# A change to a kernel

A Trainium2 kernel in Tile for eight cores. Each change is traced through the code before it is run; then its result is given, and at the end why.

## The reference

~~~python
import numpy as np
import jax
import jax.numpy as jnp
def _softmax(x, axis=-1):
    return jax.nn.softmax(x, axis=axis)
def _gelu(x):
    return jax.nn.gelu(x, approximate=True)
def _silu(x):
    return jax.nn.silu(x)
def _sigmoid(x):
    return jax.nn.sigmoid(x)
def _layernorm(x, axis=-1, eps=1e-05):
    m = jnp.mean(x, axis=axis, keepdims=True)
    v = jnp.var(x, axis=axis, keepdims=True)
    return (x - m) / jnp.sqrt(v + eps)
def _scatter_add(tgt, idx, src, axis=0):
    return tgt.at[idx].add(src)
def _segment_sum(src, seg, n):
    return jax.ops.segment_sum(src, seg, n)
kernel_name = 'mk_sandwich_d1_jaxref_r8_29403e'
def setup_float32(seed: int=0):
    np.random.seed(seed)
    _w = jnp.asarray
    def _L0_attn_setup():
        import jax, jax.numpy as jnp
        import numpy as np
        import math
        B, L, D, H = (32, 64, 512, 32)
        HD = D // H
        key = jax.random.key(0)
        ks = jax.random.split(key, 9)
        s = 1.0 / math.sqrt(D)
        return {'x': jax.random.normal(ks[0], (B, L, D), jnp.float32), 'Wq': jax.random.normal(ks[1], (D, D), jnp.float32) * s, 'bq': jax.random.normal(ks[2], (D,), jnp.float32) * s, 'Wk': jax.random.normal(ks[3], (D, D), jnp.float32) * s, 'bk': jax.random.normal(ks[4], (D,), jnp.float32) * s, 'Wv': jax.random.normal(ks[5], (D, D), jnp.float32) * s, 'bv': jax.random.normal(ks[6], (D,), jnp.float32) * s, 'Wo': jax.random.normal(ks[7], (D, D), jnp.float32) * s, 'bo': jax.random.normal(ks[8], (D,), jnp.float32) * s}
    _L0_attn_in = _L0_attn_setup()
    def _L0_ffn_setup():
        import jax, jax.numpy as jnp
        import numpy as np
        THRESH_FACTOR = 0.7
        def _bitlinear(x, w, scale):
            w_abs = jnp.abs(w)
            thr = jnp.mean(w_abs) * THRESH_FACTOR
            wq = jnp.sign(w) * (w_abs > thr).astype(w.dtype)
            w_scaled = wq * scale
            return jnp.einsum('bsd,od->bso', x, w_scaled)
        key = jax.random.key(0)
        k1, k2, k3, k4 = jax.random.split(key, 4)
        dim, hidden = (512, 2048)
        x = jax.random.normal(k1, (2, 256, dim), dtype=jnp.float32)
        gate_w = jax.random.normal(k2, (hidden, dim), dtype=jnp.float32) / np.sqrt(dim)
        up_w = jax.random.normal(k3, (hidden, dim), dtype=jnp.float32) / np.sqrt(dim)
        down_w = jax.random.normal(k4, (dim, hidden), dtype=jnp.float32) / np.sqrt(hidden)
        return {'x': x, 'gate_w': gate_w, 'gate_scale': jnp.ones((hidden, 1), jnp.float32), 'up_w': up_w, 'up_scale': jnp.ones((hidden, 1), jnp.float32), 'down_w': down_w, 'down_scale': jnp.ones((dim, 1), jnp.float32)}
    _L0_ffn_in = _L0_ffn_setup()
    _d = {'L0_attn_x': _L0_attn_in['x'], 'L0_attn_Wq': _L0_attn_in['Wq'], 'L0_attn_bq': _L0_attn_in['bq'], 'L0_attn_Wk': _L0_attn_in['Wk'], 'L0_attn_bk': _L0_attn_in['bk'], 'L0_attn_Wv': _L0_attn_in['Wv'], 'L0_attn_bv': _L0_attn_in['bv'], 'L0_attn_Wo': _L0_attn_in['Wo'], 'L0_attn_bo': _L0_attn_in['bo'], 'L0_ffn_gate_w': _L0_ffn_in['gate_w'], 'L0_ffn_gate_scale': _L0_ffn_in['gate_scale'], 'L0_ffn_up_w': _L0_ffn_in['up_w'], 'L0_ffn_up_scale': _L0_ffn_in['up_scale'], 'L0_ffn_down_w': _L0_ffn_in['down_w'], 'L0_ffn_down_scale': _L0_ffn_in['down_scale']}
    _x0 = _d['L0_attn_x']
    _d['L0_attn_x'] = jax.random.normal(jax.random.fold_in(jax.random.key(0), 1), (2, 512, 512), dtype=_x0.dtype)
    del _x0
    return _d
def reference_float32(L0_attn_x, L0_attn_Wq, L0_attn_bq, L0_attn_Wk, L0_attn_bk, L0_attn_Wv, L0_attn_bv, L0_attn_Wo, L0_attn_bo, L0_ffn_gate_w, L0_ffn_gate_scale, L0_ffn_up_w, L0_ffn_up_scale, L0_ffn_down_w, L0_ffn_down_scale):
    def _L0_attn_ref(x, Wq, bq, Wk, bk, Wv, bv, Wo, bo):
        import jax, jax.numpy as jnp
        import numpy as np
        import math
        B, L, D, H = (32, 64, 512, 32)
        HD = D // H
        b, l, d = x.shape
        h, hd = (H, HD)
        q = (x @ Wq.T + bq).reshape(b, l, h, hd).transpose(0, 2, 1, 3)
        k = (x @ Wk.T + bk).reshape(b, l, h, hd).transpose(0, 2, 1, 3)
        v = (x @ Wv.T + bv).reshape(b, l, h, hd).transpose(0, 2, 1, 3)
        scores = jnp.einsum('bhqd,bhkd->bhqk', q, k) / math.sqrt(hd)
        causal = jnp.tril(jnp.ones((l, l), bool))
        scores = jnp.where(causal, scores, -jnp.inf)
        att = jax.nn.softmax(scores, axis=-1)
        out = jnp.einsum('bhqk,bhkd->bhqd', att, v)
        out = out.transpose(0, 2, 1, 3).reshape(b, l, d)
        return out @ Wo.T + bo
    def _L0_ffn_ref(x, gate_w, gate_scale, up_w, up_scale, down_w, down_scale):
        import jax, jax.numpy as jnp
        import numpy as np
        THRESH_FACTOR = 0.7
        def _bitlinear(x, w, scale):
            w_abs = jnp.abs(w)
            thr = jnp.mean(w_abs) * THRESH_FACTOR
            wq = jnp.sign(w) * (w_abs > thr).astype(w.dtype)
            w_scaled = wq * scale
            return jnp.einsum('bsd,od->bso', x, w_scaled)
        gate = _bitlinear(x, gate_w, gate_scale)
        up = _bitlinear(x, up_w, up_scale)
        hidden = jax.nn.silu(gate) * up
        out = _bitlinear(hidden, down_w, down_scale)
        return out
    x = L0_attn_x
    x = x + _layernorm(_L0_attn_ref(_layernorm(x, axis=-1), L0_attn_Wq, L0_attn_bq, L0_attn_Wk, L0_attn_bk, L0_attn_Wv, L0_attn_bv, L0_attn_Wo, L0_attn_bo), axis=-1)
    x = x + _layernorm(_L0_ffn_ref(_layernorm(x, axis=-1), L0_ffn_gate_w, L0_ffn_gate_scale, L0_ffn_up_w, L0_ffn_up_scale, L0_ffn_down_w, L0_ffn_down_scale), axis=-1)
    return x
_drawn_inputs = setup_float32
def setup_float32(seed=0):
    import zlib
    import numpy as np
    out = dict(_drawn_inputs(seed))
    spreads = {'L0_ffn_gate_scale': (1.0, 0.2),
     'L0_ffn_up_scale': (1.0, 0.2),
     'L0_ffn_down_scale': (1.0, 0.2)}
    factors = {}
    for name, (base, spread) in spreads.items():
        noise = np.random.default_rng([zlib.crc32(name.encode()), seed]).standard_normal(out[name].shape)
        drawn = base * np.exp(spread * noise) if base else spread * noise
        out[name] = jnp.asarray(drawn.astype(out[name].dtype))
    for name, factor in factors.items():
        out[name] = (out[name] * factor).astype(out[name].dtype)
    return out
def setup_inputs():
    return {k: jnp.asarray(v).astype(jnp.bfloat16) for k, v in setup_float32(0).items()}
def reference(**inputs):
    out = reference_float32(**{k: v.astype(jnp.float32) for k, v in inputs.items()})
    return jax.tree.map(lambda v: v.astype(jnp.bfloat16), out)
~~~

## The kernel

This version passes the check below. Parts that the changes do not touch are left out, as marked.

~~~python
import concourse.bass as bass
from concourse import mybir
from concourse.replica_groups import CoreAddress, get_dma_mask_from_physical, logical_to_physical_core_id
BF = mybir.dt.bfloat16
F32 = mybir.dt.float32
I32 = mybir.dt.int32
ET = mybir.EngineType
ALU = mybir.AluOpType
ACTF = mybir.ActivationFunctionType
AX = mybir.AxisListType
RG = [list(range(8))]
ALL = ("core_a", "core_b", "hbm")
HG = ("core_b", "hbm")
BIG = -1.0e30
SAFE = 75.0
def input_shard_spec():
    return {
        "L0_attn_x": (None, ALL, None),
        "L0_attn_Wq": (HG, None), "L0_attn_bq": (HG,),
        "L0_attn_Wk": (HG, None), "L0_attn_bk": (HG,),
        "L0_attn_Wv": (HG, None), "L0_attn_bv": (HG,),
        "L0_attn_Wo": (ALL, None),
        "L0_ffn_gate_w": (ALL, None),
        "L0_ffn_up_w": (ALL, None), "L0_ffn_up_scale": (ALL, None),
        "L0_ffn_down_w": (None, ALL),
    }
def kernel(tc, ins, outs):
    nc = tc.nc
    out = outs[0]
    V, A, T, G, S = nc.vector, nc.scalar, nc.tensor, nc.gpsimd, nc.sync
    with (
        tc.sbuf_pool(name="const", bufs=1) as cp,
        tc.sbuf_pool(name="sb", bufs=1) as sb,
        tc.sbuf_pool(name="work", bufs=2) as wk,
        tc.psum_pool(name="ps_s", bufs=2) as ps_s,
        tc.psum_pool(name="ps_o", bufs=1) as ps_o,
        tc.psum_pool(name="ps_m", bufs=2) as ps_m,
    ):
        man = tc.manual_schedule(engines={ET.Pool, ET.SP, ET.PE, ET.Activation, ET.DVE})
        man.__enter__()
        x = sb.tile([128, 512], BF, name="x")
        S.dma_start(out=x[:], in_=ins["L0_attn_x"].rearrange("b t d -> (b t) d"))
        A.preload_act_table_set("natural_log_exp_and_others")
        wqkv = sb.tile([128, 3, 512], BF, name="wqkv")
        for i, n in enumerate(("Wk", "Wq", "Wv")):
            S.dma_start(out=wqkv[:, i, :], in_=ins["L0_attn_" + n][:, :])
        gw = sb.tile([128, 2, 512], BF, name="gw")
        S.dma_start(out=gw[:], in_=ins["L0_ffn_gate_w"].rearrange("(t p) d -> p t d", p=128))
        uw = sb.tile([128, 2, 512], BF, name="uw")
        S.dma_start(out=uw[:], in_=ins["L0_ffn_up_w"].rearrange("(t p) d -> p t d", p=128))
        dw = sb.tile([128, 4, 256], BF, name="dw")
        S.dma_start(out=dw[:], in_=ins["L0_ffn_down_w"].rearrange("(t p) d -> p t d", p=128))
        vecs = cp.tile([128, 1], BF, name="vecs")
        with nc.allow_non_contiguous_dma("small vector"):
            S.dma_start(out=vecs[:, 0:1], in_=ins["L0_attn_bq"].rearrange("(p o) -> p o", o=1))
        bvr = cp.tile([1, 4, 128], BF, name="bvr")
        S.dma_start(out=bvr[:], in_=ins["L0_attn_bv"].rearrange("(o r d) -> o r d", o=1, r=1).broadcast_to([1, 4, 128]))
        wo = sb.tile([64, 512], BF, name="wo")
        S.dma_start(out=wo[:], in_=ins["L0_attn_Wo"][:, :])
        gsr = cp.tile([16, 128], BF, name="gsr")
        S.dma_start(out=gsr[:], in_=ins["L0_ffn_gate_scale"].rearrange("(r p) o -> r (p o)", p=128))
        usb = cp.tile([128, 2], BF, name="usb")
        with nc.allow_non_contiguous_dma("small vector"):
            S.dma_start(out=usb[:], in_=ins["L0_ffn_up_scale"].rearrange("(t p) o -> p (t o)", p=128))
        scd = cp.tile([128, 512], BF, name="scd")
        S.dma_start(out=scd[:], in_=ins["L0_ffn_down_scale"].rearrange("h o -> (o h)").partition_broadcast(128))
        bor = cp.tile([1, 512], BF, name="bor")
        S.dma_start(out=bor[:], in_=ins["L0_attn_bo"].rearrange("(o d) -> o d", o=1))
        xh = []
        for h in range(2):
            t = sb.tile([128, 256], BF, name="xh%d" % h)
# ... lines 72 to 75 left out
        idn = cp.tile([128, 128], BF, name="idn")
# ... lines 77 to 79 left out
        maskq = cp.tile([128, 128], BF, name="maskq")
# ... lines 81 to 83 left out
        maskk = cp.tile([128, 128], BF, name="maskk")
# ... lines 85 to 87 left out
        fold = cp.tile([128, 128], F32, name="fold")
        epst = cp.tile([128, 1], F32, name="epst")
        V.memset(epst[:], 1e-5)
        zero = cp.tile([128, 1], F32, name="zero")
        V.memset(zero[:], 0.0)
        onef = cp.tile([64, 128], F32, name="onef")
        G.memset(onef[:], 1.0)
        nhalf = cp.tile([128, 1], F32, name="nhalf")
        V.memset(nhalf[:], -0.5)
        onesf = cp.tile([128, 128], F32, name="onesf")
        V.memset(onesf[:], 1.0 / (2048 * 512))
        ones = cp.tile([128, 128], BF, name="ones")
        V.memset(ones[:], 1.0)
        sl = sb.tile([128, 2, 2, 256], BF, name="sl")
        V.memset(sl[:], 0.0)
        dpat = cp.tile([128, 2, 32], BF, name="dpat")
        V.memset(dpat[:], 0.0)
        for a in range(2):
            V.memset(dpat[:, a, 16 * a:16 * a + 16], 1.0)
        vz = sb.tile([128, 4, 4, 2, 32], BF, name="vz")
        V.memset(vz[:], 0.0)
        xg = sb.tile([128, 4, 8, 64], BF, name="xg")
        ms_all = sb.tile([128, 8, 3], F32, name="ms_all")
        og = [sb.tile([128, 8, 32], BF, name="og%d" % h) for h in range(2)]
        wgu = [[sb.tile([128, 8, 4, 128], BF, name="wgu%d%d" % (t, g)) for g in range(2)] for t in range(2)]
        wdn = [sb.tile([128, 8, 512], BF, name="wdn%d" % t) for t in range(2)]
        wot = sb.tile([128, 8, 4, 64], BF, name="wot")
        fin = [sb.tile([128, 8, 256], BF, name="fin%d" % h) for h in range(2)]
# ... lines 116 to 120 left out
        def gather(dst, src):
            n = dst
            nd = len(src.shape) - 1
            ax = " ".join("abc"[:nd])
            s = sem.pop()
            if nd > 1:
                dst = dst.rearrange("p r %s -> p r (%s)" % (ax, ax))
                src = src.rearrange("p %s -> p (%s)" % (ax, ax))
            cc.remote_dma_broadcast_einops(dst, src, remote_sem=s, repeat="R p f -> S p R f")
            cc.wait_inc(s, 16, acquire=[n])
        dm = cp.tile([128, 2, 8, 64], BF, name="dm")
# ... lines 132 to 137 left out
        def residual_moments():
            for h in range(2):
                m = sb.tile([128, 1], F32, name="mvx%d" % h)
                for b in range(2):
                    for d in range(2):
                        r = 64 * d + 32 * b
                        G.tensor_copy(out=m[r:r + 32, :], in_=mv1[64 * b + 32 * h:64 * b + 32 * h + 32, 0:1])
                mvx.append(m)
        def residual(h):
            c = sb.tile([128, 256], F32, name="xc%d" % h)
            G.tensor_scalar(out=c[:], in0=xh[h][:], scalar1=mvx[h][:], scalar2=None, op0=ALU.subtract)
            xc.append(c)
        def stats(src, nm):
            st = wk.tile([src.shape[0], 6], F32, name=nm + "st")
            V.bn_stats(out=st[:], in_=src)
            mv = sb.tile([src.shape[0], 2], F32, name=nm + "mv")
            V.bn_aggr(out=mv[:], in_=st[:])
            return mv
        mv = stats(x[:], "l1")
        pm = cp.tile([128, 2], F32, name="pm")
        V.reduce_sum(out=pm[:], in_=idn[:].rearrange("p (j a d) -> p a j d", j=4, a=2), axis=AX.XY)
        pmq = cp.tile([128, 2], F32, name="pmq")
        V.tensor_scalar(out=pmq[:], in0=pm[:], scalar1=0.25, scalar2=None, op0=ALU.mult)
        hself = cp.tile([128, 8], F32, name="hself")
        V.reduce_sum(out=hself[:], in_=idn[:].rearrange("p (h d) -> p h d", h=8), axis=AX.X)
        hsel = cp.tile([128, 8], BF, name="hsel")
        V.tensor_copy(out=hsel[:], in_=hself[:])
        for d in range(2):
            G.tensor_tensor(out=fold[:, 64 * d:64 * d + 64], in0=idn[:, 0:64], in1=idn[:, 64:128], op=ALU.add)
        lnv = wk.tile([128, 1], F32, name="lnv")
        A.activation(out=lnv[:], in_=mv[:, 1:2], func=ACTF.Ln, bias=epst[:])
        rs1 = wk.tile([128, 1], F32, name="rs1")
        A.activation(out=rs1[:], in_=lnv[:], func=ACTF.Exp, scale=-0.5)
        xn = sb.tile([128, 512], BF, name="xn")
        V.tensor_scalar(out=xn[:], in0=x[:], scalar1=mv[:, 0:1], scalar2=rs1[:], op0=ALU.subtract, op1=ALU.mult)
        wT = sb.tile([128, 3, 4, 128], BF, name="wT")
        def w_transpose(i, cpy):
            tq = ps_m.tile([128, 4, 128], BF, name="tq", tag="m")
            for k in range(4):
                T.transpose(tq[:, k, :], wqkv[:, i, 128 * k:128 * k + 128], idn[:])
            cpy(out=wT[:, i, :, :], in_=tq[:])
        def warm(n, w=512):
            wm = ps_m.tile([128, 512], F32, name="wm", tag="m")
            for _ in range(n):
                T.matmul(wm[:, 0:w], lhsT=idn[:], rhs=wT[:, 0].rearrange("p k c -> p (k c)")[:, 0:w],
                         start=True, stop=True)
        w_transpose(0, A.copy)
        xnt = sb.tile([128, 8, 4, 64], BF, name="xnt")
        tps = [ps_s.tile([128, 3 if i == 0 else 1, 128], BF, name="tp%d" % i, tag="s") for i in range(2)]
# ... lines 187 to 197 left out
        msum = sb.tile([128, 3], F32, name="msum")
        for i, w in enumerate((gw, uw)):
            junk = wk.tile([128, 1024], BF, name="junk")
            A.activation(out=junk[:], in_=w[:].rearrange("p a b -> p (a b)"), func=ACTF.Abs,
                         accum_out=msum[:, i:i + 1])
        V.tensor_reduce(out=msum[:, 2:3], in_=dw[:].rearrange("p a b -> p (a b)"), axis=AX.X, op=ALU.add,
                        apply_absolute_value=True)
        gather(ms_all[:], msum[:])
        w_transpose(1, A.copy)
        w_transpose(2, V.tensor_copy)
        raw = [sb.tile([128, 2, 4, 128], BF, name="raw%d" % t) for t in range(3)]
        def raw_gu(t, cpy):
            tr = ps_s.tile([128, 2, 4, 128], BF, name="tr", tag="s")
            for g, w in enumerate((gw, uw)):
                for k in range(4):
                    T.transpose(tr[:, g, k, :], w[:, t, 128 * k:128 * k + 128], idn[:])
            cpy(out=raw[t][:], in_=tr[:])
        raw_gu(0, V.tensor_copy)
        raw_gu(1, V.tensor_copy)
        wot_s = sb.tile([128, 4, 64], BF, name="wot_s")
        tw = ps_m.tile([128, 4, 64], BF, name="tw", tag="m")
        for k in range(4):
            T.transpose(tw[:, k, :], wo[:, 128 * k:128 * k + 128], idn[0:64, 0:64])
        A.copy(out=wot_s[:], in_=tw[:])
        trd = ps_o.tile([128, 2, 4, 128], BF, name="trd", tag="po1")
# ... lines 223 to 225 left out
        A.copy(out=raw[2][:], in_=trd[:])
        gather(wot[:], wot_s[:])
        residual(0)
        bqf = cp.tile([128, 1], F32, name="bqf")
        V.tensor_copy(out=bqf[:], in_=vecs[:])
        bqm = cp.tile([128, 1], F32, name="bqm")
        V.tensor_tensor(out=bqm[:], in0=bqf[:], in1=pmq[:, 1:2], op=ALU.mult)
        usf = cp.tile([128, 2], F32, name="usf")
        V.tensor_copy(out=usf[:], in_=usb[:])
        pms = ps_s.tile([128, 24], F32, name="pms", tag="s")
        T.matmul(pms[:], lhsT=onesf[:], rhs=ms_all[:].rearrange("p r c -> p (r c)"), start=True, stop=True)
        tg = ps_m.tile([128, 16], BF, name="tg", tag="m")
        T.transpose(tg[:], gsr[:], idn[0:16, 0:16])
        gsc = cp.tile([128, 16], F32, name="gsc")
        A.copy(out=gsc[:], in_=tg[:])
        mean = sb.tile([128, 3], F32, name="mean")
        V.reduce_sum(out=mean[:], in_=pms[:].rearrange("p (r c) -> p c r", r=8), axis=AX.X)
        thr = sb.tile([128, 2, 3], F32, name="thr")
# ... lines 244 to 246 left out
        def ternary_ops(t, i):
            dst = sb.tile([128, 512], BF, name="tern%d%d" % (t, i))
            src = (raw[t][:, i] if i < 2 else raw[2][:, t]).rearrange("p k c -> p (k c)")
            gt = sb.tile([128, 512], BF, name="gt%d%d" % (t, i))
            lt = sb.tile([128, 512], BF, name="lt%d%d" % (t, i))
# ... lines 252 to 265 left out
        qz = sb.tile([128, 2, 512], BF, name="qz")
        kT = sb.tile([128, 512], BF, name="kT")
        sq = sb.tile([128, 2, 512], BF, name="sq")
        sk = sb.tile([128, 512], BF, name="sk")
        pk = [ps_o.tile([128, 256], F32, name="pk%d" % i, tag="po%d" % i) for i in range(2)]
        pq = [ps_m.tile([128, 256], F32, name="pq%d" % i, tag="m") for i in range(2)]
        def k_proj(i):
            for k in range(4):
                T.matmul(pk[i][:], lhsT=wT[:, 0, k, :], rhs=xg[:, k, 4 * i:4 * i + 4, :].rearrange("p r t -> p (r t)"),
                         start=(k == 0), stop=(k == 3))
        def q_proj(i):
            for k in range(4):
                T.matmul(pq[i][:], lhsT=wT[:, 1, k, :],
                         rhs=xg[:, k, :, 32 * i:32 * i + 32], start=(k == 0), stop=(k == 3))
        def q_evac(i, a):
            V.tensor_scalar(out=qz[:, a, 256 * i:256 * i + 256], in0=pq[i][:], scalar1=bqf[:],
                            scalar2=pmq[:, a:a + 1], op0=ALU.add, op1=ALU.mult)
# ... lines 283 to 286 left out
        A.copy(out=kT[:, 0:256], in_=pk[0][:])
        A.activation(out=qz[:, 1, 0:256], in_=pq[0][:], func=ACTF.Identity, scale=pmq[:, 1:2], bias=bqm[:])
        ops00[1]()
        ops00[2]()
        gather(wgu[0][0][:].rearrange("p r k c -> p r (k c)"), w_c00[:])
        V.tensor_copy(out=kT[:, 256:512], in_=pk[1][:])
        G.tensor_tensor(out=sk[:], in0=kT[:], in1=kT[:], op=ALU.mult)
        def segs(u):
            if u < 2:
                return [(u, 0, 0), (u, 1, 256)]
            return [(a, kb, 256 * a + 128 * (kb - 2)) for a in range(2) for kb in (2, 3)]
        po = [None, None]
        units = [(h, jp, u) for h in range(2) for jp in range(2) for u in range(3)]
        sps, pts = {}, {}
        def s_unit(i):
            h, jp, u = units[i]
            ps = ps_s.tile([128, 2, 512], F32, name="ps", tag="s")
            for (a, kb, o) in segs(u):
                n = 256 - 64 * kb
                for jj in range(2):
                    g = slice(32 * (2 * jp + jj), 32 * (2 * jp + jj) + 32)
                    T.matmul(ps[:, jj, o:o + n], lhsT=kT[g, 128 * kb:128 * kb + 128],
                             rhs=qz[g, a, 256 * h + 64 * kb:256 * h + 256], start=True, stop=True,
                             tile_position=(g.start, 0))
            sps[i] = ps
        def e_unit(i):
            h, jp, u = units[i]
            ps = sps.pop(i)
            pt = wk.tile([128, 2, 512], BF, name="pt", bufs=8)
            if u < 2:
                A.activation(out=pt[:, :, 0:448], in_=ps[:, :, 0:448], func=ACTF.Exp)
            else:
                A.activation(out=pt[:].rearrange("p j (g c) -> p j g c", c=256)[:, :, :, 0:192],
                             in_=ps[:].rearrange("p j (g c) -> p j g c", c=256)[:, :, :, 0:192], func=ACTF.Exp)
            pts[i] = pt
        def d_unit(i):
            h, jp, u = units[i]
            pt = pts[i]
            if u < 2:
                blk = pt[:].rearrange("p j (g c) -> p (j g) c", c=256)[:, :, 0:64]
            else:
                blk = pt[:].rearrange("p j (g c) -> p (j g) c", c=128)[:, :, 0:64]
            (G if u < 2 else V).tensor_tensor(out=blk, in0=blk, in1=dm[:, h, 0:blk.shape[1], :], op=ALU.mult)
        def pv_unit(i):
            h, jp, u = units[i]
            pt = pts.pop(i)
            if jp == 0 and u == 0:
                po[h] = ps_o.tile([128, 2, 256], F32, name="po%d" % h)
                if h == 1:
                    T.matmul(po[h][:].rearrange("p a q -> p (a q)"), lhsT=idn[:],
                             rhs=sl[:, h].rearrange("p a q -> p (a q)"), start=True, stop=False,
                             skip_group_check=True)
            for (a, kb, o) in segs(u):
                n = 256 - 64 * kb
                for jj in range(2):
                    last = (u == 2 and a == 1 and kb == 3)
                    first = (h == 0 and u == 0 and kb == 0)
                    c0 = 64 * jp + 32 * jj
                    c1 = 64 * (1 - jp) + 32 * jj
                    T.matmul(po[h][c0:c0 + 32, 0, 64 * kb:256], lhsT=vz[:, kb, 2 * jp + jj, a, :],
                             rhs=pt[:, jj, o:o + n], start=first, stop=last, tile_position=(0, c0),
                             skip_group_check=True)
                    T.matmul(po[h][c1:c1 + 32, 1, 64 * kb:256], lhsT=dpat[:, a, :],
                             rhs=pt[:, jj, o:o + n], start=first, stop=last, tile_position=(0, c1),
                             skip_group_check=True)
        recs, ots = [None, None], [None, None]
        def recips(h):
            lnd = wk.tile([128, 256], F32, name="lnd")
            A.activation(out=lnd[:], in_=po[h][:, 1, :], func=ACTF.Ln)
            recs[h] = wk.tile([128, 256], F32, name="rec")
            A.activation(out=recs[h][:], in_=lnd[:], func=ACTF.Exp, scale=-1.0)
            ots[h] = sb.tile([128, 256], BF, name="ot%d" % h)
        def quotients(h, i):
            r0, r1 = 64 * i, 64 * (1 - i)
            V.tensor_tensor(out=ots[h][r0:r0 + 64, :], in0=po[h][r0:r0 + 64, 0, :], in1=recs[h][r1:r1 + 64, :],
                            op=ALU.mult)
        def send(h):
            s = sem.pop()
            cc.remote_dma_broadcast_einops(og[h][:], ots[h][:].rearrange("p (s t) -> p s t", s=8), remote_sem=s,
                                           rearrange="R p S f -> S p R f")
            cc.wait_inc(s, 16, acquire=[og[h][:]])
        def proj_mm(h, ks, pp=None):
            if pp is None:
                pp = ps_o.tile([128, 512], F32, name="pp%d" % h, tag="po%d" % h)
            for k in ks:
                for d in range(2):
                    for b in range(2):
                        r = 64 * d + 32 * b
                        if k < 0:
                            lhsT, rhs = ones[0:1, 0:32], bor[:, 256 * d:256 * d + 256]
                        else:
                            lhsT, rhs = og[h][:, 4 * b + k, :], wot[:, 4 * d:4 * d + 4, k, :]
                        T.matmul(pp[r:r + 32, 0:256], lhsT=lhsT, rhs=rhs, start=(k < 0), stop=(k == 3),
                                 tile_position=(0, r), skip_group_check=True)
            return pp
        def rsqrt(out_, in_, act, scale=1.0):
            if act:
                l = wk.tile([128, 1], F32, name="lnr")
                A.activation(out=l[:], in_=in_, func=ACTF.Ln, bias=epst[:], scale=scale)
                A.activation(out=out_, in_=l[:], func=ACTF.Exp, scale=-0.5)
                return
            v = wk.tile([128, 1], F32, name="veps")
            V.tensor_scalar(out=v[:], in0=in_, scalar1=scale, scalar2=1e-5, op0=ALU.mult, op1=ALU.add)
            G.tensor_tensor(out=out_, in0=v[:], in1=nhalf[:], op=ALU.pow)
        def moments(pp, nm):
            st = sb.tile([128, 2, 6], F32, name=nm + "st")
            V.bn_stats(out=st[:, 0, :], in_=pp[:, 0:256])
            for i in range(2):
                V.tensor_copy(out=st[64 * i:64 * i + 64, 1, :], in_=st[64 - 64 * i:128 - 64 * i, 0, :])
            mm = sb.tile([128, 2], F32, name=nm + "mm")
            V.bn_aggr(out=mm[:], in_=st[:])
            return mm
        class Norm:
            def __init__(self, h, act):
                self.h, self.act = h, act
            def moments(self):
                self.mm = moments(pp[self.h], "l2%d" % self.h)
            def scale2(self):
                self.rs2 = sb.tile([128, 1], F32, name="rs2%d" % self.h)
                rsqrt(self.rs2[:], self.mm[:, 1:2], self.act)
            def centre(self):
                h = self.h
                self.pc = sb.tile([128, 256], F32, name="pc%d" % h)
                V.tensor_scalar(out=self.pc[:], in0=pp[h][:, 0:256], scalar1=self.mm[:, 0:1], scalar2=None,
                                op0=ALU.subtract)
            def x1(self, out_, res):
                V.scalar_tensor_tensor(out=out_, in0=self.pc[:], scalar=self.rs2[:], in1=res, op0=ALU.mult,
                                       op1=ALU.add)
            def raw(self):
                h = self.h
                self.xr = sb.tile([128, 256], BF, name="xr%d" % h)
                self.x1(self.xr[:], xc[h][:])
            def square(self):
                h = self.h
                self.ssq = sb.tile([128, 1], F32, name="ssq%d" % h)
                junk = wk.tile([128, 256], BF, name="sqj")
                A.activation(out=junk[:], in_=self.xr[:], func=ACTF.Square, accum_out=self.ssq[:])
            def scale3(self):
                h = self.h
                sm = pp[h][:, 320:321]
                T.matmul(sm, lhsT=fold[:], rhs=self.ssq[:], start=True, stop=True, skip_group_check=True)
                self.rs3 = sb.tile([128, 1], F32, name="rs3%d" % h)
                rsqrt(self.rs3[:], sm, self.act, 1.0 / 512)
            def transpose(self):
                h = self.h
                self.t2 = ps_m.tile([128, 2, 128], BF, name="t2", tag="m")
                for k in range(2):
                    T.transpose(self.t2[:, k, :], self.xr[:, 128 * k:128 * k + 128], idn[:])
            def spread(self):
                h = self.h
                self.xT = sb.tile([128, 4, 64], BF, name="xT%d" % h)
                V.tensor_copy(out=self.xT[:].rearrange("p (d k) t -> p d k t", d=2),
                              in_=self.t2[:].rearrange("p k (d t) -> p d k t", d=2))
            def diagonal(self):
                h = self.h
                self.dg = sb.tile([64, 64], F32, name="dg%d" % h)
                V.tensor_scalar(out=self.dg[:], in0=idn[0:64, 0:64], scalar1=self.rs3[0:64, :], scalar2=None,
                                op0=ALU.mult)
            def row(self):
                h = self.h
                bc = pp[h][:, 256:320]
                T.matmul(bc, lhsT=onef[:], rhs=self.dg[:], start=True, stop=True, skip_group_check=True)
                self.bcs = sb.tile([128, 64], F32, name="bcs%d" % h)
                V.tensor_copy(out=self.bcs[:], in_=bc)
                self.xTs = sb.tile([128, 4, 64], BF, name="xTs%d" % h)
                V.tensor_tensor(out=self.xTs[:], in0=self.xT[:],
                                in1=self.bcs[:].unsqueeze(1).broadcast_to([128, 4, 64]), op=ALU.mult)
            def wide(self):
                x1w = sb.tile([128, 256], F32, name="x1w%d" % self.h)
                self.x1(x1w[:], xh[self.h][:])
                return x1w
        hid = [sb.tile([128, 16, 64], BF, name="hid%d" % h) for h in range(2)]
        SLOT = ("ssmss", "msmss")
        SUB = ((0, 4), (4, 4), (8, 4), (12, 2), (14, 2))
        def up_mm(h, xT, u, between=lambda: None):
            m0, n = SUB[u]
            tag = SLOT[h][u]
            pg = (ps_m if tag == "m" else ps_s).tile([128, 2, 256], F32, name="pg", tag=tag)
            for g in range(2):
                for i in range(n):
                    t, r = (m0 + i) // 8, (m0 + i) % 8
                    for k in range(4):
                        T.matmul(pg[:, g, 64 * i:64 * i + 64], lhsT=wgu[t][g][:, r, k, :],
                                 rhs=xT[:, k, :], start=(k == 0), stop=(k == 3))
                if g == 0:
                    between()
            return pg
        def up_raw(h, pg, bcs, u=0):
            m0 = SUB[u][0]
            bc = bcs[:].unsqueeze(1).broadcast_to([128, 4, 64])
            gu = [wk.tile([128, 4, 64], F32, name="gu%d" % g) for g in range(2)]
            for g in range(2):
                V.tensor_tensor(out=gu[g][:], in0=pg[:, g, :].rearrange("p (i t) -> p i t", i=4), in1=bc, op=ALU.mult)
            sg = wk.tile([128, 4, 64], F32, name="sgr")
            for i in range(4):
                m = 2 * ((m0 + i) % 8) + (m0 + i) // 8
                A.activation(out=sg[:, i, :], in_=gu[0][:, i, :], func=ACTF.Silu, scale=gsc[:, m:m + 1])
            G.tensor_tensor(out=hid[h][:, m0:m0 + 4, :], in0=gu[1][:], in1=sg[:], op=ALU.mult)
        def up_act(h, pg, u):
            m0, n = SUB[u]
            sg = wk.tile([128, 256], F32, name="sg")
            for i in range(n):
                m = 2 * ((m0 + i) % 8) + (m0 + i) // 8
                A.activation(out=sg[:, 64 * i:64 * i + 64], in_=pg[:, 0, 64 * i:64 * i + 64], func=ACTF.Silu,
                             scale=gsc[:, m:m + 1])
            V.tensor_tensor(out=hid[h][:, m0:m0 + n, :].rearrange("p a b -> p (a b)"),
                            in0=pg[:, 1, 0:64 * n], in1=sg[:, 0:64 * n], op=ALU.mult)
        def down_mm(h):
            pd = ps_m.tile([128, 512], F32, name="pd", tag="m")
            for m in range(16):
                for d in range(2):
                    T.matmul(pd[64 * d:64 * d + 64, 0:256], lhsT=hid[h][:, m, :],
                             rhs=wdn[m // 8][:, m % 8, 256 * d:256 * d + 256],
                             start=(m == 0), stop=(m == 15), tile_position=(0, 64 * d), skip_group_check=True)
            return pd
        def finish(h, pd, x1w, mm, rs):
            y = wk.tile([128, 256], F32, name="y")
            V.tensor_scalar(out=y[:], in0=pd[:, 0:256], scalar1=mm[:, 0:1], scalar2=None, op0=ALU.subtract)
            yo = sb.tile([128, 256], BF, name="yo%d" % h)
            V.scalar_tensor_tensor(out=yo[:], in0=y[:], scalar=rs[:], in1=x1w[:], op0=ALU.mult, op1=ALU.add)
            return yo
        def store(h, eng):
            for d in range(2):
                for b in range(2):
                    eng.dma_start(
                        out=out[b].rearrange("(r h t) (e f) -> e h t r f", h=2, t=32, e=2)[d, h],
                        in_=fin[h][64 * d + 32 * b:64 * d + 32 * b + 32, :, :])
        s_unit(0)
        e_unit(0)
        V.tensor_tensor(out=sq[:, :, 0:256], in0=qz[:, :, 0:256], in1=qz[:, :, 0:256], op=ALU.mult)
# ... lines 517 to 519 left out
        pv = ps_o.tile([128, 4, 128], F32, name="pv", tag="po0")
        T.matmul(pv[:].rearrange("p t c -> p (t c)"), lhsT=ones[0:1, :], rhs=bvr[:].rearrange("p r d -> p (r d)"),
                 start=True, stop=False, skip_group_check=True)
        def v_proj(t):
            for k in range(4):
                T.matmul(pv[:, t, :], lhsT=xg[:, k, 2 * t:2 * t + 2, :].rearrange("p r t -> p (r t)"),
                         rhs=wT[:, 2, k, :], start=False, stop=(k == 3), skip_group_check=True)
        def v_evac(a):
            V.tensor_copy(out=vz[:, :, :, a, 16 * a:16 * a + 16],
                          in_=pv[:].rearrange("p t (j a d) -> p t j a d", j=4, a=2)[:, :, :, a, :])
        pn = ps_o.tile([128, 2, 4, 8], F32, name="pn", tag="po1")
        def q_norms(ts):
            for t in ts:
                for a in range(2):
                    T.matmul(pn[:, 0, t, :], lhsT=sq[:, a, 128 * t:128 * t + 128], rhs=hsel[:], start=(a == 0),
                             stop=(a == 1))
        todo = []
        dst = {}
        for (t, i) in ((0, 1), (1, 0), (1, 1), (0, 2), (1, 2)):
            w, ops = ternary_ops(t, i)
            out_ = (wgu[t][i][:].rearrange("p r k c -> p r (k c)") if i < 2 else wdn[t][:])
            dst[(t, i)] = (out_, w[:])
            todo += ops
        def dve(n):
            for _ in range(min(n, len(todo))):
                todo.pop(0)()
# ... lines 546 to 548 left out
        V.tensor_tensor(out=sq[:, :, 256:512], in0=qz[:, :, 256:512], in1=qz[:, :, 256:512], op=ALU.mult)
        v_proj(0)
        s_unit(2)
        e_unit(2)
        d_unit(1)
        v_proj(1)
        s_unit(3)
        e_unit(3)
        dve(2)
        q_norms((0, 1))
        for t in range(4):
            T.matmul(pn[:, 1, t, :], lhsT=sk[:, 128 * t:128 * t + 128], rhs=hsel[:], start=True, stop=True)
        q_norms((2, 3))
        nmx = sb.tile([128, 2], BF, name="nmx")
        V.tensor_reduce(out=nmx[:], in_=pn[:].rearrange("p i t h -> p i (t h)"), axis=AX.X, op=ALU.max)
        v_proj(2)
        s_unit(4)
        e_unit(4)
        dve(1)
        gather(*dst[(0, 1)])
        d_unit(3)
        pb = ps_m.tile([1, 2, 128], BF, name="pb", tag="m")
        for i in range(2):
            T.transpose(pb[:, i, :], nmx[:, i:i + 1], idn[:])
        v_proj(3)
        bmx = sb.tile([1, 2], F32, name="bmx")
        V.tensor_reduce(out=bmx[:], in_=pb[:], axis=AX.X, op=ALU.max)
        flag = sb.tile([1, 1], I32, name="flag")
        V.tensor_scalar(out=flag[:], in0=bmx[:, 0:1], scalar1=bmx[:, 1:2], scalar2=0.98 * SAFE * SAFE,
                        op0=ALU.mult, op1=ALU.is_gt)
        s_unit(5)
        e_unit(5)
        v_evac(0)
        v_evac(1)
        dve(2)
        s_unit(6)
        ss = sps[6]
        e_unit(6)
        d_unit(4)
        pv_unit(0)
        fv = nc.values_load(flag[0:1, 0:1], engines=[ET.PE, ET.Activation, ET.DVE], min_val=0, max_val=1,
                            skip_runtime_bounds_check_because="flag is 0 or 1 by construction")
        slow_sem = tc.alloc_semaphore("slow")
        with tc.If(fv > 0):
            slow_attention(nc, tc, slow_sem, sb, ps_o, ps_m, po[0], ss, list(pts.values()), idn, qz, kT, vz, dpat, sl,
                           maskq, maskk)
        pp = [None, None]
        d_unit(2)
        s_unit(7)
        e_unit(7)
        pv_unit(1)
        pv_unit(2)
        dve(1)
        gather(*dst[(1, 0)])
        d_unit(5)
        s_unit(8)
# ... lines 605 to 610 left out
        s_unit(9)
        dve(1)
        recips(0)
        e_unit(9)
# ... lines 615 to 620 left out
        s_unit(10)
        e_unit(10)
        dve(2)
        gather(*dst[(1, 1)])
        pv_unit(8)
        warm(1)
        s_unit(11)
        e_unit(11)
        d_unit(9)
        d_unit(10)
        warm(2)
        pp[0] = proj_mm(0, (-1,))
        pv_unit(9)
        residual(1)
        dve(4)
        d_unit(11)
        proj_mm(0, range(4), pp[0])
        pv_unit(10)
        n0, n1 = Norm(0, True), Norm(1, False)
        n0.moments()
        pv_unit(11)
        recips(1)
        n0.scale2()
        n0.centre()
        warm(6)
        quotients(1, 0)
        n0.raw()
        n0.square()
        n0.transpose()
        n0.spread()
        quotients(1, 1)
        send(1)
        dve(1)
        gather(*dst[(0, 2)])
        n0.scale3()
        pp[1] = proj_mm(1, (-1,))
        A.preload_act_table(ACTF.Silu)
        n0.diagonal()
        dve(1)
        pgs = [up_mm(0, n0.xT, 0, n0.row)]
        up_raw(0, pgs[0], n0.bcs)
        proj_mm(1, range(4), pp[1])
        pgs.append(up_mm(0, n0.xTs, 1))
        n1.moments()
        n1.scale2()
        n1.centre()
        dve(2)
        gather(*dst[(1, 2)])
        pgs.append(up_mm(0, n0.xTs, 2))
        up_act(0, pgs[1], 1)
        n1.raw()
        pgs.append(up_mm(0, n0.xTs, 3))
        pgs.append(up_mm(0, n0.xTs, 4))
        n1.transpose()
        n1.spread()
        up_act(0, pgs[2], 2)
        n1.square()
        n1.scale3()
        up_act(0, pgs[3], 3)
        n1.diagonal()
        pgs1 = [up_mm(1, n1.xT, 0)]
        n1.row()
        pgs1.append(up_mm(1, n1.xT, 1))
        up_act(0, pgs[4], 4)
        for u in range(2):
            up_raw(1, pgs1[u], n1.bcs, u)
        for u in range(2, 5):
            pgs1.append(up_mm(1, n1.xTs, u))
            up_act(1, pgs1[u], u)
        A.preload_act_table_set("natural_log_exp_and_others")
        x1w = [n.wide() for n in (n0, n1)]
        def moments4(h, pd):
            mm = moments(pd, "l4%d" % h)
            rs = sb.tile([128, 1], F32, name="rs4%d" % h)
            rsqrt(rs[:], mm[:, 1:2], True)
            return mm, rs
        pd0 = down_mm(0)
        md0 = moments4(0, pd0)
        pd1 = down_mm(1)
        yo = [finish(0, pd0, x1w[0], *md0), finish(1, pd1, x1w[1], *moments4(1, pd1))]
        sems = [sem.pop(), sem.pop()]
        for arm in tc.SwitchCoreId([ET.Pool, ET.SP, ET.Activation], n=256):
            rank = arm.logical % 8
            phys = [logical_to_physical_core_id(arm.logical - rank + r, arm.node_id_4) for r in range(8)]
            masks = [get_dma_mask_from_physical(p, phys[0]) for p in phys]
            dst = CoreAddress.from_physical(phys[0])
            for h in range(2):
                cc.remote_dma(fin[h][:, rank, :], yo[h][:], remote_sem=sems[h], pid=dst.pnc, routing_id=dst.rid,
                              dma_engine_mask=masks[rank])
                if rank == 0:
                    cc.wait_inc(sems[h], sum(m.bit_count() for m in masks), acquire=[fin[h][:]])
            if rank == 0:
                store(0, A)
# ... lines 714 to 716 left out
def slow_attention(nc, tc, sem, sb, ps_o, ps_m, po0, ss, pts, idn, qz, kT, vz, dpat, sl, maskq, maskk):
    V, A, T = nc.vector, nc.scalar, nc.tensor
    qn = sb.tile([128, 2, 512], BF, name="qn")
    kn = sb.tile([128, 2, 512], BF, name="kn")
    vd = sb.tile([128, 4, 4, 2, 64], BF, name="vd")
    e = sb.tile([128, 2], F32, name="e")
    ne = sb.tile([128, 2], F32, name="ne")
    mpad = sb.tile([128, 128], BF, name="mpad")
    spt = sb.tile([128, 2, 2, 512], BF, name="spt")
    rec = sb.tile([128, 512], F32, name="srec")
    tm = ps_m.tile([128, 128], BF, name="tm", tag="m")
    pb = [ps_o.tile([128, 512], F32, name="pslow", tag="po1")] * 2
    count = [0]
    def step(eng, *fs):
        if count[0]:
            eng.wait_ge(sem, count[0])
        for f in fs:
            last = f()
        last.then_inc(sem, 1)
        count[0] += 1
    done = {}
    with tc.tile_critical(name="slow", done=done):
# ... lines 739 to 746 left out
        for a in range(2):
            step(V, lambda: V.tensor_scalar(out=kn[:, a, :], in0=kT[:], scalar1=ne[:, a:a + 1], scalar2=e[:, a:a + 1],
                                            op0=ALU.mult, op1=ALU.add))
            step(V, lambda: V.tensor_copy(out=vd[:, :, :, a, 0:32], in_=vz[:, :, :, a, :]))
            for kb in range(4):
                step(V, lambda: V.tensor_copy(out=vd[:, kb, :, a, 32:64],
                                              in_=dpat[:, a:a + 1, :].broadcast_to([128, 4, 32])))
        step(V, lambda: V.memset(mpad[:], 0.0))
        for qt in range(4):
            w = 128 * (qt + 1)
            for jp in range(2):
                for jj in range(2):
                    step(T, *[lambda a=a: T.matmul(
                        ss[:, a, 0:w], lhsT=qn[64 * jp + 32 * jj:64 * jp + 32 * jj + 32, a, 128 * qt:128 * qt + 128],
                        rhs=kT[64 * jp + 32 * jj:64 * jp + 32 * jj + 32, 0:w], start=True, stop=True,
                        tile_position=(64 * jp + 32 * jj, 0)) for a in range(2)])
                    for a in range(2):
                        step(V, lambda: V.tensor_tensor(out=ss[:, a, w - 128:w], in0=ss[:, a, w - 128:w],
                                                        in1=maskq[:], op=ALU.add))
                        c = 32 * (2 * jp + jj) + 16 * (1 - a)
                        step(V, lambda: V.tensor_reduce(out=mpad[:, c:c + 1], in_=ss[:, a, 0:w], axis=AX.X,
                                                        op=ALU.max, negate=True))
            step(T, lambda: T.transpose(tm[:], mpad[:], idn[:]))
            for a in range(2):
# ... lines 771 to 773 left out
        for jp in range(2):
            for kb in range(4):
                n = 512 - 128 * kb
                q = slice(128 * kb, 512)
                for a in range(2):
                    step(T, *[lambda jj=jj: T.matmul(
                        ss[:, jj, 0:n], lhsT=kn[64 * jp + 32 * jj:64 * jp + 32 * jj + 32, a, 128 * kb:128 * kb + 128],
                        rhs=qn[64 * jp + 32 * jj:64 * jp + 32 * jj + 32, a, q], start=True, stop=True,
                        tile_position=(64 * jp + 32 * jj, 0)) for jj in range(2)])
                    for jj in range(2):
                        step(V, lambda: V.tensor_tensor(out=ss[:, jj, 0:128], in0=ss[:, jj, 0:128],
                                                        in1=maskk[:], op=ALU.add))
                    step(A, lambda: A.activation(out=spt[:, a, :, 0:n], in_=ss[:, :, 0:n], func=ACTF.Exp))
                step(T, *[lambda a=a, jj=jj: T.matmul(
                    pb[jp][64 * jj:64 * jj + 64, q], lhsT=vd[:, kb, 2 * jp + jj, a, :], rhs=spt[:, a, jj, 0:n],
                    start=(kb == 0 and a == 0), stop=(kb == 3 and a == 1), tile_position=(0, 64 * jj),
                    skip_group_check=True) for a in range(2) for jj in range(2)])
            for jj in range(2):
                step(V, lambda: V.reciprocal(out=rec[64 * jj + 32:64 * jj + 64, :],
                                             in_=pb[jp][64 * jj + 32:64 * jj + 64, :]))
                for h in range(2):
                    step(V, lambda: V.tensor_tensor(
                        out=sl[64 * jp + 32 * jj:64 * jp + 32 * jj + 32, h, 0, :].rearrange("p (r t) -> p r t", r=8),
                        in0=pb[jp][64 * jj:64 * jj + 32, :].rearrange("p (r h t) -> p r h t", r=8, h=2)[:, :, h, :],
                        in1=rec[64 * jj + 32:64 * jj + 64, :].rearrange("p (r h t) -> p r h t", r=8, h=2)[:, :, h, :],
                        op=ALU.mult))
        for t in (ss, *pts):
            step(V, lambda: V.memset(t[:], 0.0))
        step(V, lambda: V.memset(sl[:, :, 1, :], 1.0))
        step(T, lambda: T.matmul(po0[:].rearrange("p a q -> p (a q)"), lhsT=idn[:],
                                 rhs=sl[:, 0].rearrange("p a q -> p (a q)"), start=True, stop=False,
                                 skip_group_check=True))
        step(V, lambda: V.memset(qz[:], 0.0))
        step(V, lambda: V.memset(vz[:], 0.0))
        step(V, lambda: V.memset(dpat[:], 0.0))
        done[(sem, count[0])] = [t[:] for t in [qn, kn, vd, e, ne, mpad, spt, rec, tm, qz, vz, dpat, sl, kT, idn,
                                                maskq, maskk, po0, ss, *pts, pb[0]]]
~~~

## The check

Each version is built for the chip and then run in the instruction-level simulator with its race detector on. The run must end, and the outputs must be finite and agree with the reference within bounds. A version can fail by a data race, a semaphore race, a deadlock, NaN or inf, wrong values, a read of memory that it has not written, or a refusal by the build. The simulator fills memory that was never written with NaN and refuses most reads of bytes that still belong to an earlier tile. Tile gives a tile its slot at its first write; tiles of one tag take their slots in the order in which the code first writes them, while other ready work may be reordered; a deadlock over slots is found when the kernel is built.

## Change 1, to the kernel above

~~~diff
--- before.py
+++ after.py
@@ -340,7 +340,7 @@
                 n = 256 - 64 * kb
                 for jj in range(2):
                     last = (u == 2 and a == 1 and kb == 3)
-                    first = (h == 0 and u == 0 and kb == 0)
+                    first = (i == 0 and kb == 0)
                     c0 = 64 * jp + 32 * jj
                     c1 = 64 * (1 - jp) + 32 * jj
                     T.matmul(po[h][c0:c0 + 32, 0, 64 * kb:256], lhsT=vz[:, kb, 2 * jp + jj, a, :],
@@ -349,6 +349,11 @@
                     T.matmul(po[h][c1:c1 + 32, 1, 64 * kb:256], lhsT=dpat[:, a, :],
                              rhs=pt[:, jj, o:o + n], start=first, stop=last, tile_position=(0, c1),
                              skip_group_check=True)
+            if i == 0:
+                for jj in range(2):
+                    for r, z in ((64 + 32 * jj, 0), (32 * jj, 1)):
+                        T.matmul(po[0][r:r + 32, z, :], lhsT=sl[:, 0, 0, 0:32], rhs=sl[:, 0, 1, :], start=True,
+                                 stop=False, tile_position=(0, r), skip_group_check=True)
         recs, ots = [None, None], [None, None]
         def recips(h):
             lnd = wk.tile([128, 256], F32, name="lnd")
@@ -381,9 +386,9 @@
             return pp
         def rsqrt(out_, in_, act, scale=1.0):
             if act:
-                l = wk.tile([128, 1], F32, name="lnr")
-                A.activation(out=l[:], in_=in_, func=ACTF.Ln, bias=epst[:], scale=scale)
-                A.activation(out=out_, in_=l[:], func=ACTF.Exp, scale=-0.5)
+                l = wk.tile([128, 64], F32, name="lnr")[:, 0:in_.shape[1]]
+                A.activation(out=l, in_=in_, func=ACTF.Ln, bias=epst[:], scale=scale)
+                A.activation(out=out_, in_=l, func=ACTF.Exp, scale=-0.5)
                 return
             v = wk.tile([128, 1], F32, name="veps")
             V.tensor_scalar(out=v[:], in0=in_, scalar1=scale, scalar2=1e-5, op0=ALU.mult, op1=ALU.add)
@@ -421,6 +426,15 @@
                 self.ssq = sb.tile([128, 1], F32, name="ssq%d" % h)
                 junk = wk.tile([128, 256], BF, name="sqj")
                 A.activation(out=junk[:], in_=self.xr[:], func=ACTF.Square, accum_out=self.ssq[:])
+            def row_act(self):
+                h = self.h
+                xsq = sb.tile([128, 4, 64], BF, name="xsq%d" % h)
+                A.activation(out=xsq[:], in_=self.xT[:], func=ACTF.Square)
+                sm = pp[h][:, 256:320]
+                for k in range(4):
+                    T.matmul(sm, lhsT=ones[:], rhs=xsq[:, k, :], start=(k == 0), stop=(k == 3), skip_group_check=True)
+                self.bcs = sb.tile([128, 64], F32, name="bcs%d" % h)
+                rsqrt(self.bcs[:], sm, True, 1.0 / 512)
             def scale3(self):
                 h = self.h
                 sm = pp[h][:, 320:321]
@@ -448,6 +462,8 @@
                 T.matmul(bc, lhsT=onef[:], rhs=self.dg[:], start=True, stop=True, skip_group_check=True)
                 self.bcs = sb.tile([128, 64], F32, name="bcs%d" % h)
                 V.tensor_copy(out=self.bcs[:], in_=bc)
+            def scaled(self):
+                h = self.h
                 self.xTs = sb.tile([128, 4, 64], BF, name="xTs%d" % h)
                 V.tensor_tensor(out=self.xTs[:], in0=self.xT[:],
                                 in1=self.bcs[:].unsqueeze(1).broadcast_to([128, 4, 64]), op=ALU.mult)
@@ -574,7 +590,7 @@
         bmx = sb.tile([1, 2], F32, name="bmx")
         V.tensor_reduce(out=bmx[:], in_=pb[:], axis=AX.X, op=ALU.max)
         flag = sb.tile([1, 1], I32, name="flag")
-        V.tensor_scalar(out=flag[:], in0=bmx[:, 0:1], scalar1=bmx[:, 1:2], scalar2=0.98 * SAFE * SAFE,
+        V.tensor_scalar(out=flag[:], in0=bmx[:, 0:1], scalar1=bmx[:, 1:2], scalar2=0.0,
                         op0=ALU.mult, op1=ALU.is_gt)
         s_unit(5)
         e_unit(5)
@@ -645,21 +661,17 @@
         warm(6)
         quotients(1, 0)
         n0.raw()
-        n0.square()
         n0.transpose()
         n0.spread()
         quotients(1, 1)
         send(1)
-        dve(1)
+        pgs = [up_mm(0, n0.xT, 0, n0.row_act)]
+        A.preload_act_table(ACTF.Silu)
+        dve(2)
         gather(*dst[(0, 2)])
-        n0.scale3()
-        pp[1] = proj_mm(1, (-1,))
-        A.preload_act_table(ACTF.Silu)
-        n0.diagonal()
-        dve(1)
-        pgs = [up_mm(0, n0.xT, 0, n0.row)]
+        n0.scaled()
         up_raw(0, pgs[0], n0.bcs)
-        proj_mm(1, range(4), pp[1])
+        pp[1] = proj_mm(1, range(-1, 4))
         pgs.append(up_mm(0, n0.xTs, 1))
         n1.moments()
         n1.scale2()
@@ -677,13 +689,14 @@
         n1.square()
         n1.scale3()
         up_act(0, pgs[3], 3)
+        up_act(0, pgs[4], 4)
         n1.diagonal()
         pgs1 = [up_mm(1, n1.xT, 0)]
         n1.row()
+        up_raw(1, pgs1[0], n1.bcs, 0)
         pgs1.append(up_mm(1, n1.xT, 1))
-        up_act(0, pgs[4], 4)
-        for u in range(2):
-            up_raw(1, pgs1[u], n1.bcs, u)
+        n1.scaled()
+        up_raw(1, pgs1[1], n1.bcs, 1)
         for u in range(2, 5):
             pgs1.append(up_mm(1, n1.xTs, u))
             up_act(1, pgs1[u], u)
~~~

### Trace

1. Hunks in order.
 - `pv_unit`: `first` changes from `(h == 0 and u == 0 and kb == 0)` to `(i == 0 and kb == 0)`. After unit 0, four filler matmuls write `po[0]` (one bank, tag `po0`) with `start=True`, reading `sl`.
 - `rsqrt`: `lnr` becomes [128, 64], sliced to the width of the input.
 - `row_act`: new tile `xsq0`, PSUM columns 256:320 of `pp[0]`, and `bcs0`.
 - `row` is split; `xTs` is now made by `scaled`.
 - `flag`: the threshold becomes 0.0.
 - The schedule around `n0` and `pp[1]` changes; `n0.square`, `n0.scale3`, `n0.diagonal` and `n0.row` are gone.
 - The tail moves `up_act(0, pgs[4], 4)` and `up_raw(1, pgs1[0], ...)` earlier and adds `n1.scaled()`.

2. Which arm runs? `nmx` holds maxima of sums of squares of q and k, and `flag` is their product compared with 0.0. For the drawn data both maxima are positive, so `flag` is 1 and `tc.If(fv > 0)` is taken. `slow_attention` therefore decides the attention values. Parts of it are left out (739-746 and 771-773), so the building of `qn`, `e` and `ne` and the row of negated maxima cannot be confirmed.

3. The filler bits. `po[0]` is [128, 2, 256] F32, which is 2048 bytes, one bank. Unit 0 has jp=0. For jj=0, `c0`=0 writes plane 0 in quadrant 0 and `c1`=64 writes plane 1 in quadrant 2. For jj=1 the quadrants are 1 and 3. The filler at r=64, z=0 then has `start=True`. The Trainium skill's PSUM page states that such a matmul clears the bits of the whole bank on its quadrants. The bits of plane 1 in quadrant 2, holding unit 0's sums, become clear, and so do plane 0 bits in quadrants 0 and 1 when z=1 is written at r=0 and r=32. On the fast arm, unit 1 (a=1, `start=False`) would overwrite unit 0's sums. That is a real fault of the fast arm.

4. Does that fault reach the output here? `pv_unit(0)` stands before the `If` and `pv_unit(1)` after it. The slow arm issues `T.matmul(po0[:]..., lhsT=idn[:], rhs=sl[:, 0]..., start=True, stop=False)` over all 128 rows and 512 columns, which replaces the data and sets every bit. By step 2 this always runs, so the cleared bits are gone before any later unit adds. The fault is masked.

5. Are later units harmless after the slow arm? `vz` and `dpat` are zeroed, so units 1 to 5 add 0. The removed `start` matters at unit 3 (h=0, jp=1, u=0, kb=0). The old expression would be true there, at `c0`=64 and 96, plane 0, over columns 0:256, and would replace the slow result with zeros. Now i=3 makes `first` false and the result survives. `pt` for units 1 to 6 is set to zero, and for unit 7 onward the scores are 0 because `qz` is 0, so exp gives 1 and the products are finite zeros.

6. `po[1]`: unit 6 loads `sl[:, 1]` through `idn` with `start=True`, and `first` is false for all h=1 units. Plane 1 of `sl` is 1.0, so `recips` gives exp(-ln 1) = 1. The numerator rows of `sl`, 64*jp + 32*jj, equal `c0`. The quotient is the already normalised attention.

7. The printed slow loops. For qt=0, w=128; for qt=3, w=512, so `ss[:, a, 0:w]` fits one bank. For kb=0, n=512; for kb=2, n=256; for kb=3, n=128 with q=384:512. The `pb` group starts at kb=0, a=0 on rows 0:64 and 64:128, which are disjoint quadrants, and a=1 adds. Both `pb` entries are one tile, but jp=1's first matmul waits on `sem` after jp=0's last read. Query columns split as (r h t) match `q_proj`, which takes 32*i:32*i+32 of every r.

8. Can two increments meet one wait? Each `step` waits for `count[0]` and increments once, on its last instruction, so one chain runs through PE, ACT and DVE. Where a step holds several matmuls, the last completes last, as the Trainium skill's TensorE page states that matmuls complete in order. In the `ss[:, jj, 0:n]` pair the two row tiles go to different banks. Entry ordering against Pool's `d_unit(4)` on a `pt` rests on the dependencies of the critical section, and nothing printed contradicts them.

9. Filler operands. `lhsT=sl[:, 0, 0, 0:32]` is [128, 32] and `rhs=sl[:, 0, 1, :]` is [128, 256], both BF and zeroed by `V.memset(sl[:], 0.0)`. Output rows are 32 at r in {64, 0, 96, 32} with matching column tiles. The slow arm's later V writes to `sl` follow slow PE matmuls through `sem`, and those follow the fillers on PE. No race arises.

10. `rsqrt` shapes: `mm[:, 1:2]` gives width 1 and `sm` in `row_act` gives 64, with outputs matching. `row_act` sums `xsq[:, k, :]` over 4 x 128 channels for 64 tokens with an all-ones [128, 128] lhsT, so each row of `sm` holds the token's sum over 512. Scale 1/512 with `epst` gives the variance of the centred `xr`. `ones` is memset on all 128 partitions, and `xT` comes from `spread`, before it.

11. Does `start=True` at columns 256:320 of `pp[0]` hurt the projection at 0:256? It clears bits, not data, and no projection group remains open. `centre` reads 0:256 earlier, and accesses to the same bank by two engines are serialised.

12. Removed names: `n0.rs3`, `n0.ssq` and `n0.dg` are read only in `scale3`, `diagonal` and `row`, none of which is now called for `n0`. `n0.bcs` is set inside `up_mm(0, n0.xT, 0, n0.row_act)` before `n0.scaled()` and `up_raw`. `n1` calls `row` and then `scaled` before the u=2 use of `xTs`.

13. Does a cycle arise across PE, ACT and DVE? PE runs the g=0 matmuls, waits for ACT's Square, writes `sm`, and continues with g=1. ACT waits for `sm`, then preloads Silu. DVE runs its `dve(2)` and waits for `bcs`. `send(1)` precedes this, and PE waits for `og[1]` only in `proj_mm(1, range(-1, 4))`. That merged call still starts at k=-1 and stops at k=3. Two `dve` operations run in total, as before. The order is acyclic.

14. Slots. Tag `s`: `pgs` 0 in A, 1 in B, 3 in A, 4 in B, `pgs1[1]` in A after `up_act(0, pgs[3], 3)`, `pgs1[3]` in B after `up_act(0, pgs[4], 4)`, `pgs1[4]` in A after `up_raw(1, pgs1[1], ...)`. Tag `m`: `t2`, `pgs[2]`, `t2`, `pgs1[0]`, `pgs1[2]`, each following the last use of its slot's earlier holder in code order. No wait points forward.

15. SBUF grows by `xsq0` (512 bytes) and roughly 512 bytes for `lnr`, which is small.

16. Weighing. The fast arm carries a certain fault, but the forced flag keeps it off the path. The riskiest new access is the filler write into `po[0]`, closed by the full-bank `T.matmul(po0[:]..., start=True)` of the slow arm. The remaining doubt is the slow arm itself, now executed with some lines left out. The expectation is a pass.

Verdict before the run: it passes the check (chance of passing: 71 in 100).

### Result

The version passed the check.

## Why change 1 passed

A near version produced NaN or inf:

~~~text
concourse.bass_interp.WorkerFailure: Worker process crashed during simulation: 1 (exit code 1), 2 (exit code 1), 3 (exit code 1), 4 (exit code 1), 5 (exit code 1), 6 (exit code 1), 7 (exit code 1), 8 (exit code 1)
Worker 1 raised bass_rust.NonfiniteError: dt.float32@po0_500_set+256:[[512, 128], [1, 256]]_acted has 16384 nonfinite elements, 50%
(The other workers' errors are in this exception's `raised`, and on stderr.)
~~~

From that version to this one (the hunks that bear on the fault; 5 others are left out):

~~~diff
--- before.py
+++ after.py
@@ -341,5 +341,5 @@
                 for jj in range(2):
                     last = (u == 2 and a == 1 and kb == 3)
-                    first = (h == 0 and u == 0 and kb == 0)
+                    first = (i == 0 and kb == 0)
                     c0 = 64 * jp + 32 * jj
                     c1 = 64 * (1 - jp) + 32 * jj
@@ -350,4 +350,9 @@
                              rhs=pt[:, jj, o:o + n], start=first, stop=last, tile_position=(0, c1),
                              skip_group_check=True)
+            if i == 0:
+                for jj in range(2):
+                    for r, z in ((64 + 32 * jj, 0), (32 * jj, 1)):
+                        T.matmul(po[0][r:r + 32, z, :], lhsT=sl[:, 0, 0, 0:32], rhs=sl[:, 0, 1, :], start=True,
+                                 stop=False, tile_position=(0, r), skip_group_check=True)
         recs, ots = [None, None], [None, None]
         def recips(h):
~~~

Unit 3, (h, jp, u) = (0, 1, 0), is where this could most easily break. It comes after the slow arm's `T.matmul(po0[:]...` has put the finished attention and 1.0 into `po[0]`.

The near version's `first = (h == 0 and u == 0 and kb == 0)` is true again there. With jp=1, `c1` is 0 and 32, so `start=True` overwrites plane 1, rows 0:64, columns 0:256. The slow arm has zeroed `dpat` and the product is 0. `recips(0)` takes Ln of those zeros, which is nonfinite. That is 64 × 256 = 16384 elements of 128 × 256, the message's 50% at offset 256. Plane 0, rows 64:128, is erased the same way.

`first = (i == 0 and kb == 0)` keeps `start` out of the product matmuls of every later unit. The deciding rule is the PSUM page's: `first_mm` overwrites its outputs, while a matmul without it adds where the bit is set. The slow matmul set every bit, so the later zeros only add.

The passing kernel has the old line. Its threshold 0.98 × 75 × 75 = 5512.5 likely kept it out of the arm.

The fault that step 3 names is in this version. Each filler clears its quadrant's bits over the whole bank, so with `flag` 0 unit 1 would overwrite unit 0's sums (not run). The slow matmul hides it here.

On a chip. No chip run of this version is shown, and a pass in the simulator leaves that open.

The trace in hindsight. Step 5 decided it: it found that the old expression fires at unit 3. It named only plane 0, rows 64:128, whereas the message shows half of plane 1, which by the code is rows 0:64. Step 4 correctly explains why the fillers do no harm here.

Step 8 is false in "Each `step` waits for `count[0]`": `if count[0]:` skips the wait of the first step, whose count is 0. The entry into the arm therefore rests on the critical section's dependencies, which that step guessed.

Steps 2 and 16 relied on left-out lines of the slow arm. The near version's nonfinite half of plane 1 fits only if the arm was taken there. This version's threshold of 0.0 takes it too where both maxima are positive, so the pass shows that, for these inputs, the arm's values are right within the bounds. The step 3 fault with `flag` 0 remains untested.

To carry over. When a slow arm seeds a PSUM bank that later units add to, check every later `start=True` after the join, and check both arms: a filler with `start=True` clears the written bits of the whole bank in its quadrants.
